# A change to a kernel

A Trainium2 kernel in raw Bass. Each change is traced through the code before it is run; then its result is given, and at the end why.

## The inputs

The reference program's inputs, by name, type and shape:

~~~text
L0_attn_x: float32 [8, 1024, 256]
L0_attn_A: float32 [256, 16, 16]
L0_attn_Bm: float32 [256, 16]
L0_attn_Cm: float32 [256, 16]
L0_attn_Dm: float32 [256]
L0_attn_ln_w: float32 [256]
L0_attn_ln_b: float32 [256]
L0_attn_W_out: float32 [256, 256]
L0_attn_b_out: float32 [256]
L0_ffn_router_weight: float32 [8, 256]
L0_ffn_correction_bias: float32 [8]
L0_ffn_w_gate: float32 [8, 256, 128]
L0_ffn_w_up: float32 [8, 256, 128]
L0_ffn_w_down: float32 [8, 128, 256]
L0_ffn_sw_gate: float32 [256, 128]
L0_ffn_sw_up: float32 [256, 128]
L0_ffn_sw_down: float32 [128, 256]
L1_attn_w_qkv: float32 [768, 256]
L1_attn_w_o: float32 [256, 256]
L1_ffn_wg: float32 [256, 8]
L1_ffn_w1: float32 [8, 256, 1024]
L1_ffn_b1: float32 [8, 1024]
L1_ffn_w2: float32 [8, 1024, 256]
L1_ffn_b2: float32 [8, 256]
~~~

## The kernel

This version passes the check below. Parts that the changes do not touch are left out, as marked.

~~~python
import concourse.bass as bass
from concourse import mybir
from contextlib import ExitStack
class Steps:
    def __init__(self, eng, sem):
        self.eng, self.sem, self.n, self.trip, self.per, self.base, self.first = eng, sem, 0, None, 0, 0, 0
    def mark(self, ins):
        ins.then_inc(self.sem, 1)
        self.n += 1
    def value(self):
        return self.n if self.trip is None else self.trip * self.per + (self.n - self.first * self.per)
    def settle(self):
# ... lines 13 to 24 left out
):
# ... lines 26 to 29 left out
    P = 128
    NB, S, D = x_in.shape
    TB = S // P
    NT = NB * TB
    N = NB * S
    ST = A_in.shape[1]
    CG = P // ST
    NG = D // CG
# ... lines 38 to 42 left out
    ROW = D + 2
    Q0 = 2 * NT + E
# ... lines 45 to 48 left out
    TR = 4
# ... lines 50 to 53 left out
    w2_v = w2_in.rearrange("e (k p) d -> e p k d", p=P)
    kpad = nc.dram_tensor("conv_kernels", [D, 2 * P], f32).ap()
    disp = nc.dram_tensor("dispatched", [TRASH + 2 * N, ROW], f32).ap()
    yexp = nc.dram_tensor("expert_rows", [2 * N + Q0 * P, D], f32).ap()
    y_h = yexp[0:2 * N, :].rearrange("(h t p k) d -> h p t k d", p=P, t=4, k=2)
    disp1 = disp[0:E * CAP, :].rearrange("(n t p) c -> n p t c", p=P, t=4)
    NBLK = E * CT // 4
    ctx = ExitStack()
    with ctx:
        def sb(name, shape, dt=f32, c=ctx):
            return c.enter_context(nc.sbuf_tensor(name, shape, dt))
        def pb(name, shape, dt=f32, c=ctx):
            return c.enter_context(nc.psum_tensor(name, shape, dt))
        sems = {}
        def sem(name):
            if name not in sems:
                sems[name] = ctx.enter_context(nc.semaphore(name))
            return sems[name]
        ident = sb("ident", [P, P])
        flip = sb("flip", [P, P])
        tri = sb("tri", [P, P], bf16)
        ones_b = sb("ones_b", [P, P], bf16)
        mask8 = sb("mask8", [P, CG])
        warm = sb("warm", [P, 1])
        half_neg = sb("half_neg", [P, TB])
        zeros = sb("zeros", [P, 2 * ROW])
        part = sb("part", [P, 1])
        w8 = sb("w8", [P, E])
        iota8 = sb("iota8", [P, E])
        cb = sb("cb", [P, E])
        rw = sb("rw", [P, DK, E])
        cols = sb("cols", [P, 16])
        gates = sb("gates", [P, NT, 2])
        slot_u = sb("slot_u", [P, NT, 2], u32)
        tile_e = sb("tile_e", [1, Q0], i32)
        ef = sb("ef", [P, Q0])
        vq = sb("vq", [P, Q0])
        tq = sb("tq", [P, Q0])
        mv = sb("mv", [P, 2, TB, 2])
        bst = sb("bst", [P, 2, TB, 6])
        vare = sb("vare", [P, 2, TB])
        rstd = sb("rstd", [P, 2, TB])
        cB = ExitStack()
        ub = sb("ub", [P, NG, 2 * P], f32, cB)
# ... lines 98 to 104 stand in the diff
        yb = sb("yb", [P, NT, D])
        rdiff = sb("rdiff", [P, NT])
        valid1 = sb("valid1", [P, NT, 2])
        gates1 = sb("gates1", [P, NT, 2])
        vq1 = sb("vq1", [P, E * CT])
        tq1 = sb("tq1", [P, E * CT])
        idx = sb("idx", [P, 4])
        eidx = sb("eidx", [P, 2, 4, 1], u32)
        idf = sb("idf", [P, 2, 4])
        idxu = sb("idxu", [P, 4, 1], u32)
        cX = ExitStack()
        xn = sb("xn", [P, NT, ROW], f32, cX)
        sgu = sb("sgu", [P, DK, 2 * I], f32, cX)
        sdn = sb("sdn", [P, D], f32, cX)
        bo = sb("bo", [P, D], f32, cX)
        cW = ExitStack()
        xl = sb("xl", [P, 2, TB, D], f32, cW)
        cW.close()
        cW = ExitStack()
        q8 = sb("q8", [P, Q0, E], f32, cW)
        cW.close()
        cW = ExitStack()
        wgu = sb("wgu", [P, E * DK, 2 * I], f32, cW)
        cW.close()
        cE1 = ExitStack()
        yl = sb("yl", [P, 2, 4, 2, D], f32, cE1)
        cS = ExitStack()
        vv = sb("vv", [P, NG, P + 1], f32, cS)
        bcg = sb("bcg", [2 * NG, P], f32, cS)
        bc = sb("bc", [P, 2 * NG], f32, cS)
        bbd = sb("bbd", [P, NG, CG], f32, cS)
        dcg = sb("dcg", [CG, NG], f32, cS)
        cR = ExitStack()
        nst = sb("nst", [P, 2, TB, D], f32, cR)
        xt = sb("xt", [P, 2, 2, DK, P], f32, cR)
        cR.close()
        hs = sb("hs", [P, NG, NB, TB], f32, cS)
        cQ = ExitStack()
        rt = [sb(f"rt{i}", [P, NT, E], f32, cQ) for i in range(7)]
        mb = sb("mb", [P, NT, E], bf16, cQ)
        r1 = [sb(f"r1_{i}", [P, NT, 2], f32, cQ) for i in range(6)]
        iq = sb("iq", [P, Q0], f32, cQ)
        iq128 = sb("iq128", [P, Q0], f32, cQ)
        trq = sb("trq", [P, Q0], f32, cQ)
        nvq = sb("nvq", [P, Q0], f32, cQ)
        i64 = sb("i64", [P, NT], f32, cQ)
        se = [sb(f"se{i}", [P, E], f32, cQ) for i in range(6)]
        cQ.close()
        th = sb("th", [P, TR, CG, P], f32, cS)
        vst = sb("vst", [P, 2, P], f32, cS)
        hb = sb("hb", [P, 2, CG, NT], f32, cS)
# ... lines 156 to 195 left out
        oh1s = sb("oh1s", [P, NT, E], f32, cE)
        key1s = sb("key1s", [P, NT], f32, cE)
        pos1s = sb("pos1s", [P, NT], f32, cE)
        carry = sb("carry", [P, 2, E], f32, cE)
        one64 = sb("one64", [P, E * TB], f32, cE)
        slot1 = sb("slot1", [P, NT, 2], u32, cE)
        f64 = [sb(f"f64_{i}", [P, NT], f32, cE) for i in range(3)]
        g64 = z4[:, :, :].rearrange("p a d -> p (a d)")[:, 0:NT * E].rearrange("p (t e) -> p t e", e=E)
# ... lines 204 to 228 left out
        bank = [pb(f"bank{i}", [P, 512]) for i in range(8)]
# ... lines 230 to 238 left out
        def before(n):
            lv, g, gr = chunks[n]
            own = [i for i, g0, gr0 in level(lv - 1) if g0 < g + gr] if lv else []
# ... lines 242 to 254 left out
        def _(sp):
            sp.dma_start(bcg[0:NG, :], Bm_in.rearrange("(g l) n -> g (l n)", l=CG)).then_inc(sem("state_in"), 16)
            sp.dma_start(bcg[NG:2 * NG, :], Cm_in.rearrange("(g l) n -> g (l n)", l=CG)).then_inc(sem("state_in"), 16)
            sp.dma_start(cb[:, :], cb_in.partition_broadcast(P)).then_inc(sem("cb_in"), 16)
            with nc.allow_non_contiguous_dma(reason="small"):
# ... lines 260 to 263 left out
                with sp.Fori(0, NB // 2) as t:
# ... lines 265 to 267 left out
                sp.dma_start(dcg[:, :], Dm_in.rearrange("(g l) -> l g", l=CG)).then_inc(sem("dcg_in"), 16)
# ... lines 269 to 273 left out
                with sp.Fori(0, Q0 // 2) as j:
# ... lines 275 to 278 left out
                sp.dma_start(kpad[:, 0:P].rearrange("(g l) j -> l g j", l=CG), kev[:, :, :]).then_inc(sem("kpad_in"), 16)
# ... lines 280 to 283 left out
                toep = bass.AP(kpad.tensor, 0, [[CG * 2 * P, NG], [1, P], [2 * P, CG], [1, P]])
                for r in range(TR):
                    sp.dma_start(th[:, r, :, :], toep[r]).then_inc(sem(f"th_in{r}"), 16)
                with sp.Fori(1, NG // TR) as t:
                    for r in range(TR):
                        sp.wait_ge(sem("y_ps"), t * TR + (r - TR + 1))
                        sp.dma_start(th[:, r, :, :], toep[ds(t * TR + r, 1)].rearrange("o s l i -> s (o l) i")).then_inc(sem(f"th_in{r}"), 16)
# ... lines 291 to 298 left out
                with sp.Fori(1, Q0 // 8) as t:
# ... lines 300 to 312 left out
                with sp.Fori(1, NB) as t:
# ... lines 314 to 325 left out
                with sp.Fori(1, NBLK // 2) as n:
                    for r in range(2):
                        rows(n * 2 + r, r, False)
                sp.wait_ge(sem("f_stored"), 1)
                def out_load(t, r):
                    sp.dma_start(ol[:, r, :, :, :], y_h[ds(t * 2 + r, 1)].rearrange("o p t k d -> p (o t) k d")).then_inc(sem(f"ol_in{r}"), 16)
                for r in range(2):
                    out_load(0, r)
                with sp.Fori(1, NB) as t:
                    for r in range(2):
                        sp.wait_ge(sem("oo"), t * 2 + (r - 1))
                        out_load(t, r)
        @block.gpsimd
        def _(pool):
            for j, (ap, v) in enumerate(((ident, 0.0), (flip, 0.0), (tri, 1.0), (ones_b, 1.0), (mask8, 1.0), (half_neg, -0.5), (zeros, 0.0))):
                last = nc.gpsimd.memset(ap[:, :], v)
                if ap is zeros:
                    last.then_inc(sem("zeros"), 1)
                else:
                    last.then_inc(sem("consts0"), 1)
            pool.wait_ge(sem("consts0"), 6)
            nc.gpsimd.affine_select(out=ident[:, :], in_=ident[:, :], compare_op=ALU.not_equal, fill=1.0, base=0,
                                    pattern=[[-1, P]], channel_multiplier=1).then_inc(sem("consts"), 1)
            nc.gpsimd.affine_select(out=flip[:, :], in_=flip[:, :], compare_op=ALU.not_equal, fill=1.0, base=1 - P,
                                    pattern=[[1, P]], channel_multiplier=1).then_inc(sem("consts"), 1)
            nc.gpsimd.affine_select(out=tri[:, :], in_=tri[:, :], compare_op=ALU.is_gt, fill=0.0, base=0,
                                    pattern=[[1, P]], channel_multiplier=-1).then_inc(sem("consts"), 1)
            nc.gpsimd.affine_select(out=mask8[:, :], in_=mask8[:, :], compare_op=ALU.is_ge, fill=0.0, base=0,
                                    pattern=[[-ST, CG]], channel_multiplier=1).then_inc(sem("consts"), 1)
            pool.wait_ge(sem("consts"), 4)
            nc.gpsimd.affine_select(out=mask8[:, :], in_=mask8[:, :], compare_op=ALU.is_gt, fill=0.0, base=ST,
                                    pattern=[[ST, CG]], channel_multiplier=-1).then_inc(sem("consts"), 1)
            io = dict(allow_small_or_imprecise_dtypes=True)
            nc.gpsimd.iota(part[:, :], [[0, 1]], base=0, channel_multiplier=1, **io).then_inc(sem("consts"), 1)
            nc.gpsimd.iota(iota8[:, :], [[1, E]], base=0, channel_multiplier=0, **io).then_inc(sem("consts"), 1)
            nc.gpsimd.iota(w8[:, :], [[-1, E]], base=E, channel_multiplier=0, **io).then_inc(sem("consts"), 1)
            nc.gpsimd.iota(xn[:, :, D:D + 1], [[2 * P, NT], [0, 1]], base=0, channel_multiplier=2, **io).then_inc(sem("consts"), 1)
            for b in range(NB):
                pool.wait_ge(sem("ln0_var"), b + 1)
                nc.gpsimd.tensor_tensor(rstd[:, b % 2, :], vare[:, b % 2, :], half_neg[:, :], ALU.pow).then_inc(sem("ln0_rstd"), 1)
            pool.wait_ge(sem("logits0"), 1)
            pool.wait_ge(sem("xn_done"), NB)
            nc.gpsimd.iota(iq[:, :], [[1, Q0]], base=0, channel_multiplier=0, **io).then_inc(sem("iotas"), 1)
# ... lines 369 to 375 stand in the diff
            for i in range(NT):
                for k in range(2):
                    nc.gpsimd.indirect_dma_start(disp, bass.IndirectOffsetOnAxis(ap=slot_u[:, i, k:k + 1], axis=0),
                                                 xn[:, i, :], None).then_inc(sem("dispatched0"), 16)
            pool.wait_ge(sem("dispatched0"), 16 * 2 * NT)
            pool.sem_inc(sem("scattered0"), 1)
            with pool.Fori(0, Q0 // 8) as t:
                for r in range(2):
                    pool.wait_ge(sem("e_idxu"), t * 2 + (r + 1))
                    for a in range(4):
                        pool.wait_ge(sem("ey"), t * 8 + (4 * r + a + 1))
                        pool.sem_inc(sem("pool_passed"), 1)
                        nc.gpsimd.indirect_dma_start(yexp, bass.IndirectOffsetOnAxis(ap=eidx[:, r, a, :], axis=0), ey[:, r, a, :], None).then_inc(sem(f"e_out{r}"), 16)
            for r in range(2):
                pool.wait_ge(sem(f"e_out{r}"), 64 * (Q0 // 8))
            pool.sem_inc(sem("e_stored"), 1)
            nc.gpsimd.memset(one64[:, :], 1.0).then_inc(sem("consts1"), 1)
            nc.gpsimd.memset(carry[:, :, :], 0.0).then_inc(sem("consts1"), 1)
            nc.gpsimd.iota(f64[2][:, :], [[P, NT]], base=TRASH, channel_multiplier=1, **io).then_inc(sem("consts1"), 1)
            nc.gpsimd.iota(t128[:, :, :], [[0, E], [P, CT]], base=0, channel_multiplier=1, **io).then_inc(sem("consts1"), 1)
            nc.gpsimd.iota(tq1[:, :], [[P, E * CT]], base=2 * N, channel_multiplier=1, **io).then_inc(sem("consts1"), 1)
            nc.gpsimd.iota(ef[:, 0:E * CT], [[1, E], [0, CT]], base=0, channel_multiplier=0, **io).then_inc(sem("consts1"), 1)
            def pows(k, n):
                pool.wait_ge(sem(("z_var", "x1_var")[k]), n + 1)
                nc.gpsimd.tensor_tensor(erstd[:, k, :], evar[:, k, :], half_neg[:, 0:4], ALU.pow).then_inc(sem(("z_rstd", "x1_rstd")[k]), 1)
            def put1(b, half):
                pool.wait_ge(sem("slot1"), b + 1)
                for i in range(b * TB + half * 4, b * TB + half * 4 + 4):
                    nc.gpsimd.indirect_dma_start(disp, bass.IndirectOffsetOnAxis(ap=slot1[:, i, 0:1], axis=0),
                                                 xn[:, i, :], None).then_inc(sem("dispatched1"), 16)
            pows(0, 0)
            for n in range(2 * NB):
                pool.wait_ge(sem("xg_in"), 16 * (n + 1))
                nc.gpsimd.tensor_tensor(xg[:, :, :], xg[:, :, :], xn[:, 4 * n:4 * n + 4, 0:D], ALU.add).then_inc(sem("xg_sum"), 1)
                if n >= 5:
                    put1((n - 5) // 2, (n - 5) % 2)
                if n + 1 < 2 * NB:
                    pows(0, n + 1)
                pows(1, n)
            for n in range(2 * NB - 1, 2 * NB + 4):
                put1((n - 4) // 2, n % 2)
            pool.wait_ge(sem("slot1_second"), 1)
            for i in range(NT):
                nc.gpsimd.indirect_dma_start(disp, bass.IndirectOffsetOnAxis(ap=slot1[:, i, 1:2], axis=0),
                                             xn[:, i, :], None).then_inc(sem("dispatched1"), 16)
            pool.wait_ge(sem("dispatched1"), 16 * 2 * NT)
# ... lines 422 to 461 left out
            with pool.Fori(0, E // 2 - 1) as t:
# ... lines 463 to 468 left out
        @block.scalar
        def _(act):
            with nc.allow_non_contiguous_dma(reason="rows of a state matrix"):
                act.dma_start(a_in, A_in.rearrange("(g l) n m -> (l n) g m", l=CG)).then_inc(sem("state_in"), 16)
            act.wait_ge(sem("consts"), 9)
            for c in range(NG // 4):
                act.wait_ge(sem("at_ps"), c + 1)
                nc.scalar.activation(vb[:, 4 * c:4 * c + 4, P:], bank[3 + c % 2][:, :].rearrange("p (g m) -> p g m", g=4), ACT.Copy).then_inc(sem("at_bd"), 1)
            act.wait_ge(sem("v0"), 1)
            nc.scalar.activation(vb[:, :, P - 1:P], bank[7][:, 2 * NG:3 * NG].unsqueeze(2), ACT.Copy).then_inc(sem("v_first"), 1)
            def ln_part(b, h):
                if h == TB // 2:
                    act.wait_ge(sem("ln0_rows"), b + 1)
                    nc.scalar.activation(xn[:, b * TB:(b + 1) * TB, 0:D], nst[:, b % 2, :, :], ACT.Copy).then_inc(sem("xn_done"), 1)
                else:
                    n = b * TB // 2 + h
                    act.wait_ge(sem("tp_ready"), n + 1)
                    if n >= 2:
                        act.wait_ge(sem("xt_used"), n - 1)
                    nc.scalar.activation(xt[:, h % 2, :, :, :], view(h % 2, "p (a c m) -> p a c m", a=2, c=DK), ACT.Copy).then_inc(sem("xt_ready"), 1)
            def store_chunk(n):
                lv, g, gr = chunks[n]
                m = 1 << lv
                if n == level(LV - 1)[0][0]:
                    act.wait_ge(sem("v_done"), n)
                    nc.scalar.activation(vv[:, :, m:P], vb[:, :, m:P], ACT.Copy).then_inc(sem("v_half"), 1)
                    nc.scalar.activation(vv[:, :, P:P + 1], bc[:, NG:2 * NG].unsqueeze(2), ACT.Copy).then_inc(sem("v_half"), 1)
                to = vb if lv < LV - 1 else vv
                ps = bank[4 + 2 * (n % 2)][:, 0:gr * (m + P)].rearrange("p (g w) -> p g w", g=gr)
                act.wait_ge(sem("v_ps"), n + 1)
                nc.scalar.activation(to[:, g:g + gr, P - 2 * m:P - m], ps[:, :, 0:m], ACT.Copy)
                nc.scalar.activation(vb[:, g:g + gr, P:], ps[:, :, m:], ACT.Copy).then_inc(sem("v_done"), 1)
            for what, i, h in plan:
                if what == "chunk":
                    store_chunk(i)
                else:
                    ln_part(i, h)
                if (what, i, h) == ("ln", NB - 1, LNP - 1):
                    act.wait_ge(sem("logits0"), 1)
                    act.wait_ge(sem("xn_done"), NB)
                    nc.scalar.activation(rt[0][:, :, :], view(2, "p (a c) -> p a c", c=E), ACT.Sigmoid).then_inc(sem("sig0"), 1)
            for c in range(NG // 4):
                act.wait_ge(sem("k_ps"), c + 1)
                nc.scalar.activation(kev[:, 4 * c:4 * c + 4, :], bank[3 + c % 2][0:CG, :].rearrange("p (g j) -> p g j", g=4), ACT.Copy).then_inc(sem("k_out"), 1)
# ... lines 513 to 521 stand in the diff
                    act.wait_ge(sem("y_ps"), g - 1)
                    act.sem_inc(sem("act_passed"), 1)
                nc.scalar.activation(vst[:, r:r + 1, :], vv[:, ds(g, 1), 0:P], ACT.Copy).then_inc(sem("vst"), 1)
            def store_y(g, r):
                act.wait_ge(sem("y_ps"), g + 1)
                act.sem_inc(sem("act_passed"), 1)
# ... lines 528 to 534 stand in the diff
            for r in range(2):
                store_y(NG - 2 + r, r)
            nc.scalar.activation(warm[:, :], part[:, :], ACT.Silu).then_inc(sem("warm"), 1)
            def expert0(q, r, parts=(0, 1, 2)):
                if 0 in parts:
                    act.wait_ge(sem("eT_ps"), q + 1)
                    if not isinstance(q, int) or q >= 2:
                        act.wait_ge(sem("eg_ps"), q - 1)
                    nc.scalar.activation(eT[:, r, :, :], bank[r][:, 0:DK * P].rearrange("p (k m) -> p k m", k=DK), ACT.Copy).then_inc(sem("eT"), 1)
                if 1 in parts and (not isinstance(q, int) or q >= 1):
                    act.wait_ge(sem("eg_ps"), q)
                    if not isinstance(q, int) or q >= 3:
                        act.wait_ge(sem("eh"), q - 2)
                    nc.scalar.activation(esg[:, 1 - r, :], bank[3 - r][:, 0:I], ACT.Silu).then_inc(sem("esg"), 1)
                if 2 in parts and (not isinstance(q, int) or q >= 2):
                    act.wait_ge(sem("ehT_ps"), q - 1)
                    if not isinstance(q, int) or q >= 4:
                        act.wait_ge(sem("ey_ps"), q - 3)
                    nc.scalar.activation(ehT[:, r, :], bank[4 + r][:, 0:P], ACT.Copy).then_inc(sem("ehT"), 1)
            for q in range(8):
                expert0(q, q % 2)
            with act.Fori(1, Q0 // 8) as t:
                for a in range(8):
                    expert0(t * 8 + a, a % 2)
            expert0(Q0, Q0 % 2, (1, 2))
            expert0(Q0 + 1, (Q0 + 1) % 2, (2,))
            def end_copy(n):
                if not isinstance(n, int) or n >= 1:
                    act.wait_ge(sem("xT_ps"), n)
                    act.wait_ge(sem("xs4"), n)
                act.sem_inc(sem("act_passed"), 1)
                nc.scalar.activation(xs4[:, :, :], xn[:, ds(n * 4, 4), 0:D], ACT.Copy).then_inc(sem("xs4"), 1)
            def end_xT(n):
                act.wait_ge(sem("xT_ps"), n + 1)
                if not isinstance(n, int) or n >= 1:
                    act.wait_ge(sem("gu4_ps"), n)
                for k in range(DK):
                    nc.scalar.activation(xT4[:, k, :], bank[k][:, :], ACT.Copy).then_inc(sem("xT4"), 1)
            def end_gelu(n):
                act.wait_ge(sem("zT_ps"), n + 1)
                if not isinstance(n, int) or n >= 1:
                    act.wait_ge(sem("o_ps"), n)
                for k in range(DK):
                    nc.scalar.activation(gT4[:, k, :], bank[k][:, :], ACT.Gelu, bias=cols[:, 2 + k:3 + k],
# ... lines 579 to 584 left out
            def end_rows(n):
                act.wait_ge(sem("n4"), n + 1)
                act.sem_inc(sem("act_passed"), 1)
                nc.scalar.activation(xn[:, ds(n * 4, 4), 0:D], n4[:, :, :], ACT.Copy).then_inc(sem("xn1"), 1)
            def end_nT(n, b, r):
                for j in range(2):
# ... lines 591 to 595 left out
                    for k in range(DK):
                        nc.scalar.activation(nT[:, j, k, :], bank[6][:, k * 2 * P:(k + 1) * 2 * P], ACT.Copy,
# ... lines 598 to 618 left out
            with act.Fori(1, NB - 1) as b:
# ... lines 620 to 627 left out
            def high(n):
                act.wait_ge(sem("fT_ps"), n + 1)
                act.wait_ge(sem("h_ps"), n * HK)
                for k in range(DK):
                    nc.scalar.activation(fTh[:, k, :], bank[k][:, :], ACT.Copy).then_inc(sem("fTh"), 1)
# ... lines 633 to 639 left out
            for k in range(DK):
                nc.scalar.activation(fTh[:, k, :], bank[k][:, :], ACT.Copy).then_inc(sem("fTh"), 1)
# ... lines 642 to 647 left out
            with act.Fori(0, E - 1) as e:
# ... lines 649 to 658 left out
            with act.Fori(0, NB) as t:
# ... lines 660 to 664 left out
        def _(pe):
# ... lines 666 to 668 left out
            def turn(b, h):
# ... lines 670 to 674 left out
                for a in range(2):
                    for c in range(DK):
                        last = nc.tensor.transpose(bank[h % 2][:, (a * DK + c) * P:(a * DK + c + 1) * P],
                                                   nst[:, b % 2, 2 * h + a, c * P:(c + 1) * P], ident[:, :])
# ... lines 679 to 695 left out
            def double(n):
                lv, g0, gr = chunks[n]
# ... lines 698 to 702 left out
                for side, mat, cols_, done in ((0, vb, ub, "u_ps"), (1, ub, vb, "v_ps")):
                    wm = m if side == 0 and lv == LV - 1 else w
                    for i in range(gr):
                        last = nc.tensor.matmul(bank[3 + 2 * (n % 2) + side][:, i * w:i * w + wm], mat[:, g0 + i, P:],
                                                cols_[:, g0 + i, P - m:P - m + wm], start=True, stop=True)
                    last.then_inc(sem(done), 1)
            pe.wait_ge(sem("state_in"), 48)
            nc.tensor.transpose(bank[7][:, 0:2 * NG], bcg[:, :], ident[0:2 * NG, 0:2 * NG]).then_inc(sem("bc_ps"), 1)
            pe.wait_ge(sem("a_bd"), 1)
            for c in range(NG // 4):
                if c >= 2:
                    pe.wait_ge(sem("at_bd"), c - 1)
                for g in range(4):
                    last = nc.tensor.transpose(bank[3 + c % 2][:, g * P:(g + 1) * P], ub[:, 4 * c + g, P:], ident[:, :])
                last.then_inc(sem("at_ps"), 1)
            pe.wait_ge(sem("bc"), 1)
            for g in range(NG):
                last = nc.tensor.matmul(bank[7][:, 2 * NG + g:2 * NG + g + 1], ub[:, g, P:], bc[:, NG + g:NG + g + 1], start=True, stop=True)
            last.then_inc(sem("v0"), 1)
            pe.wait_ge(sem("at_bd"), NG // 4)
            pe.wait_ge(sem("v_first"), 1)
            for what, i, h in plan:
                if what == "ln":
                    ln_part(i, h)
                    continue
                if i == RANKS_BEFORE:
                    pe.wait_ge(sem("chosen0"), 1)
                    nc.tensor.matmul(bank[0][:, :], tri[:, :], mb[:, :, :].rearrange("p a e -> p (a e)"), start=True, stop=True)
                    nc.tensor.matmul(bank[1][:, :], ones_b[:, :], mb[:, :, :].rearrange("p a e -> p (a e)"), start=True, stop=True).then_inc(sem("ranks0"), 1)
                double(i)
            for side in "uv":
                pe.wait_ge(sem(side + "_done"), len(chunks))
            pe.wait_ge(sem("v_half"), 2)
            for c in range(NG // 4):
                if c >= 2:
                    pe.wait_ge(sem("k_out"), c - 1)
                for g in range(4):
                    gg = 4 * c + g
                    last = nc.tensor.matmul(bank[3 + c % 2][0:CG, g * P:(g + 1) * P], bbd[:, gg, :], vv[:, gg, 1:P + 1], start=True, stop=True)
                last.then_inc(sem("k_ps"), 1)
            for c in range(NG // 4):
                if c >= 2:
                    pe.wait_ge(sem("pt"), c - 1)
                for g in range(4):
                    last = nc.tensor.transpose(bank[5 + c % 2][:, g * P:(g + 1) * P], ub[:, 4 * c + g, 0:P], ident[:, :])
                last.then_inc(sem("pt_ps"), 1)
# ... lines 749 to 769 stand in the diff
                    pe.wait_ge(sem("vst"), t * 2 + (r + 1))
                    pe.wait_ge(sem("hb"), t * 2 + (r + 1))
                    if not isinstance(t, int) or t:
                        pe.wait_ge(sem("y_done"), t * 2 + (r - 1))
                    nc.tensor.matmul(bank[6 + r][:, :], vst[:, r, :], hb[:, r, :, :].rearrange("p l i -> p (l i)"),
                                     start=True, stop=False, skip_group_check=True)
                    pe.wait_ge(sem(f"th_in{2 * h2 + r}"), u * 16 + 16)
                    for l in range(CG):
                        last = nc.tensor.matmul(bank[6 + r][:, l * NT:(l + 1) * NT], th[:, 2 * h2 + r, l, :],
# ... lines 779 to 787 stand in the diff
            for j in range(3):
                for kd in range(DK):
                    for ko in range(DK):
                        last = nc.tensor.transpose(bank[j][:, kd * D + ko * P:kd * D + (ko + 1) * P],
                                                   wraw[:, j, ko, kd * P:(kd + 1) * P], ident[:, :])
                last.then_inc(sem("wT_ps"), 1)
            pe.wait_ge(sem("wT"), 3)
            pe.wait_ge(sem("y_done"), NG)
            pe.wait_ge(sem("wgu_in"), 32)
            pe.wait_ge(sem("wdn_in"), 16)
            def expert_registers(name):
                regs = [pe.alloc_register(f"{name}{i}") for i in range(3 + 8)]
                def read(t, a):
                    pe.reg_load(regs[a + 3], tile_e[0:1, ds(t * 8 + a, 1)])
                def value(a):
                    return bass.RuntimeValue.of_register_unchecked(regs[a + 3], min_val=0, max_val=E - 1)
                return regs, read, value
            def turn0(q, a, w):
                r = a % 2
                if a % 4 == 0:
                    pe.wait_ge(sem(f"er_in{a // 4}"), w)
                if not isinstance(q, int) or q >= 2:
                    pe.wait_ge(sem("eT"), q - 1)
                for k in range(DK):
                    last = nc.tensor.transpose(bank[r][:, k * P:(k + 1) * P], er[:, a // 4, a % 4, k * P:(k + 1) * P], ident[:, :])
                last.then_inc(sem("eT_ps"), 1)
            def up0(q, r, e):
                pe.wait_ge(sem("eT"), q + 1)
                if not isinstance(q, int) or q >= 2:
                    pe.wait_ge(sem("eh"), q - 1)
                for k in range(DK):
                    w = wgu[:, :, :].rearrange("p (e k) i -> p e (k i)", k=DK)[:, ds(e, 1), k * 2 * I:(k + 1) * 2 * I]
                    last = nc.tensor.matmul(bank[2 + r][:, 0:2 * I], eT[:, r, k, :], w.rearrange("p o i -> p (o i)"),
                                            start=(k == 0), stop=(k == DK - 1))
                last.then_inc(sem("eg_ps"), 1)
            def back0(q, r):
                pe.wait_ge(sem("eh"), q + 1)
                if not isinstance(q, int) or q >= 2:
                    pe.wait_ge(sem("ehT"), q - 1)
                nc.tensor.transpose(bank[4 + r][:, 0:P], eh[:, r, :], ident[:, :]).then_inc(sem("ehT_ps"), 1)
            def down0(q, r, e):
                pe.wait_ge(sem("ehT"), q + 1)
                if not isinstance(q, int) or q >= 2:
                    pe.wait_ge(sem("ey"), q - 1)
# ... lines 832 to 852 left out
            with pe.Fori(1, Q0 // 8) as t:
# ... lines 854 to 865 left out
            def end_turn(n, src, turned, ready, free, freed, done):
# ... lines 867 to 869 left out
                for k in range(DK):
                    for a in range(4):
                        o, rows_ = bank[k][:, a * P:(a + 1) * P], src[:, a, k * P:(k + 1) * P]
                        if turned is ident:
                            last = nc.tensor.transpose(o, rows_, ident[:, :])
# ... lines 875 to 897 left out
            def end_router(n, b, r):
                for j in range(2):
# ... lines 900 to 902 left out
                    for k in range(DK):
                        for a in range(2):
                            last = nc.tensor.transpose(bank[6][:, (2 * k + a) * P:(2 * k + a + 1) * P], n4[:, 2 * j + a, k * P:(k + 1) * P], ident[:, :])
# ... lines 906 to 920 left out
            def end_step(b, r, last=False):
                n = b * 2 + r
                if not last:
                    end_turn(n + 1, xs4, ident, "xs4", "gT4", n * 2 + 2, "xT_ps")
# ... lines 925 to 936 left out
            end_turn(0, xs4, ident, "xs4", None, 0, "xT_ps")
# ... lines 938 to 941 left out
            with pe.Fori(1, NB - 1) as b:
# ... lines 943 to 961 left out
            def turn2(n, r, w):
                pe.wait_ge(sem(f"fr_in{r}"), w)
                pe.wait_ge(sem("fTl"), n * 2 + 2)
                for k in range(DK):
                    for a in range(4):
                        last = nc.tensor.transpose(bank[k][:, a * P:(a + 1) * P], fr[:, r, a, k * P:(k + 1) * P], ident[:, :])
# ... lines 968 to 980 left out
            def down2(e, n, r, par):
                pe.wait_ge(sem("w_split"), e * 4 + 4)
                pe.wait_ge(sem("fy_free"), n + 1)
                for j in range(HK):
                    pe.wait_ge(sem("h_lo"), n * HK + (j + 3))
                    for a in range(4):
                        o = bank[4 + 2 * par + a // 2][:, (a % 2) * D:(a % 2 + 1) * D]
                        hh, hl = hTh[:, j, a * P:(a + 1) * P], hTl[:, j, a * P:(a + 1) * P]
                        for i, (x, y) in enumerate(((hh, w2h), (hh, w2l), (hl, w2h))):
                            last = nc.tensor.matmul(o, x, y[:, r, j, :], start=(j == 0 and i == 0 and a % 2 == 0),
                                                    stop=(j == HK - 1 and i == 2), skip_group_check=True)
# ... lines 992 to 1000 left out
            with pe.Fori(0, E // 2 - 1) as t:
# ... lines 1002 to 1008 left out
        def _(dve):
# ... lines 1010 to 1016 left out
            full = [P, NG, CG, ST]
            w.run(v.tensor_tensor(ub[:, :, P:].rearrange("p g (l m) -> p g l m", l=CG), a_in.unsqueeze(2).broadcast_to(full),
# ... lines 1019 to 1022 left out
            w.mark(v.tensor_copy(ub[:, :, P - 1], bc[:, 0:NG]))
            fb = [P, NG, CG]
# ... lines 1025 to 1049 left out
            def store_chunk(n):
# ... lines 1051 to 1054 left out
                last = v.tensor_copy(ub[:, g:g + gr, P - 2 * m:P - m], ps[:, :, 0:m])
                if lv < LV - 1:
                    dve.wait_ge(sem("v_ps"), n + 1)
                    last = v.tensor_copy(ub[:, g:g + gr, P:], ps[:, :, m:])
# ... lines 1059 to 1063 left out
            def bce(ap):
                return ap.unsqueeze(1).broadcast_to([P, NT, E])
            def bct(ap):
                return ap.unsqueeze(2).broadcast_to([P, NT, E])
# ... lines 1068 to 1079 left out
            def routing():
# ... lines 1081 to 1104 left out
                c.run(v.tensor_tensor(t3[:, :, :].rearrange("p t (g k) -> p (t g) k", g=2), sc[:, :, :].rearrange("p t (g k) -> p (t g) k", g=2),
                                      e_[:, :, :].rearrange(fl).unsqueeze(2).broadcast_to([P, 2 * NT, G2]), ALU.mult))
# ... lines 1107 to 1113 left out
                c.run(v.tensor_scalar(xn[:, :, D + 1], key, -1.0, float(E), ALU.mult, ALU.add))
# ... lines 1115 to 1147 left out
                c.run(v.tensor_copy(cnt[:, :], flat(run).rearrange(et, e=E)[:, :, NT - 1]))
# ... lines 1149 to 1152 left out
                c.run(v.tensor_tensor(flat(tot).rearrange(et, e=E), cnt[:, :].unsqueeze(2).broadcast_to([P, E, NT]),
                                      i64[:, :].unsqueeze(1).broadcast_to([P, E, NT]), ALU.is_gt))
# ... lines 1155 to 1192 left out
                c.run(v.tensor_reduce(nvq[:, :], q8[:, :, :], AX.X, ALU.add))
                yield
                c.run(v.tensor_tensor(nvq[:, :], nvq[:, :], iq128[:, :], ALU.subtract))
                yield
                c.run(v.tensor_scalar(vq[:, :], nvq[:, :], part[:, 0:1], None, ALU.is_gt))
                yield
                c.run(v.tensor_tensor(tq[:, :], vq[:, :], trq[:, :], ALU.mult))
                yield
                c.run(v.tensor_tensor(tq[:, :], trq[:, :], tq[:, :], ALU.subtract))
                yield
                dve.sem_inc(sem("routed0"), 1)
            ln_stats(0)
            ln_rows(0)
            ln_stats(1)
            steps = routing()
            for what, i, h in plan:
                if what == "ln":
                    continue
                lv, c_ = chunks[i][0], i - level(chunks[i][0])[0][0]
                if i == RANKS_BEFORE:
                    while not chosen:
                        next(steps)
                store_chunk(i)
                if 2 * lv < NB:
                    if c_ == 2:
                        ln_rows(2 * lv + 1)
                    if 2 * lv + 2 < NB:
                        if c_ == 4:
                            ln_stats(2 * lv + 2)
                        if c_ == 8:
                            ln_rows(2 * lv + 2)
                        if c_ == 9:
                            ln_stats(2 * lv + 3)
                else:
                    for _ in range(2):
                        next(steps, None)
            for _ in steps:
                pass
            dve.wait_ge(sem("k_out"), NG // 4)
            dve.wait_ge(sem("dcg_in"), 16)
            v.tensor_tensor(kev[:, :, P - 1], kev[:, :, P - 1], dcg[:, :], ALU.add).then_inc(sem("kernels"), 1)
            for g in range(NG + 1):
                if g < NG:
# ... lines 1236 to 1247 stand in the diff
                        dve.wait_ge(sem("y_ps"), t * 2 + (r - 1))
                    sh = [P, CG, NT]
# ... lines 1250 to 1256 stand in the diff
                v.tensor_copy(w[:, :, :].rearrange("p k d -> p (k d)"), bank[j][:, :]).then_inc(sem("wT"), 1)
            z = st
            def numbers(u, r, t):
                z.run(v.tensor_tensor(idx[:, :], er[:, r, :, D + 1], ef[:, ds(u * 4, 4)], ALU.is_equal))
                z.run(v.tensor_tensor(idx[:, :], idx[:, :], er[:, r, :, D], ALU.add))
                dve.sem_inc(sem("e_idx"), 1)
                z.run(v.tensor_tensor(idx[:, :], idx[:, :], vq[:, ds(u * 4, 4)], ALU.mult))
                z.run(v.tensor_tensor(eidx[:, r, :, 0], idx[:, :], tq[:, ds(u * 4, 4)], ALU.add))
                dve.sem_inc(sem("e_idxu"), 1)
            def expert0(q, a, t, parts=(0, 1)):
                loop = not isinstance(q, int)
                r = a % 2
                if 0 in parts:
                    dve.wait_ge(sem("esg"), q + 1)
                    if loop or q >= 2:
                        dve.wait_ge(sem("ehT_ps"), q - 1)
                    v.tensor_tensor(eh[:, r, :], bank[2 + r][:, I:2 * I], esg[:, r, :], ALU.mult).then_inc(sem("eh"), 1)
                if 1 in parts and (loop or q >= 2):
                    b = (a - 2) % 8
                    half, u = b // 4, (t - 1 if a < 2 else t) * 2 + b // 4
                    if b % 4 == 0:
                        dve.wait_ge(sem(f"er_in{half}"), t * 16 + 16)
                        if loop:
                            dve.wait_ge(sem(f"e_out{half}"), t * 64)
                        numbers(u, half, t)
                    dve.wait_ge(sem("ey_ps"), q - 1)
                    v.tensor_copy(ey[:, half, b % 4, :], bank[6 + r][:, 0:D]).then_inc(sem("ey"), 1)
            for q in range(8):
                expert0(q, q, 0)
            with dve.Fori(1, Q0 // 8) as t:
                z.enter(t, 8, 1)
                for a in range(8):
                    expert0(t * 8 + a, a, t)
            z.leave(Q0 // 8 - 1)
            for a in range(2):
                expert0(Q0 + a, a, Q0 // 8, (1,))
            y = st
            def row(n, a):
                return yb[:, ds(n * 4 + a, 1), :].rearrange("p o d -> p (o d)")
            def stats(k, n):
                for a in range(4):
                    y.mark(v.bn_stats(est[:, a, :], row(n, a)))
                y.settle()
# ... lines 1300 to 1364 left out
            def end_slots(b):
# ... lines 1366 to 1387 left out
                y.run(v.tensor_scalar(xn[:, ds(b * TB, TB), D + 1], key1s[:, ds(b * TB, TB)], -1.0, float(E), ALU.mult, ALU.add))
# ... lines 1389 to 1426 left out
            with dve.Fori(2, NB - 1) as b:
# ... lines 1428 to 1436 left out
            y.run(v.tensor_tensor(g64, oh1s[:, :, :], carry[:, 0, :].unsqueeze(1).broadcast_to([P, NT, E]), ALU.mult))
# ... lines 1438 to 1504 left out
            with dve.Fori(0, E // 2 - 1) as t:
# ... lines 1506 to 1531 left out
            with dve.Fori(1, NB) as t:
# ... lines 1533 to 1558 left out
~~~

## The check

Each version is built for the chip and then run in the instruction-level simulator with its race detector on. The run must end, and the outputs must be finite and agree with the reference within bounds. A version can fail by a data race, a semaphore race, a deadlock, NaN or inf, wrong values, a read of memory that it has not written, or a refusal by the build. The simulator fills memory that was never written with NaN and refuses most reads of bytes that still belong to an earlier tile. The race detector takes semaphore waits and drains, with what follows from them, as order. Queue order serves between TensorE's matmuls and transposes, except in the row-tile case below; on another engine it does not order a compute instruction's write after an earlier compute instruction's read, whatever the distance. It also counts as data races, when nothing orders them, two engines on one PSUM bank and 32-partition quadrant, reads included; two matmuls from different row tiles of one tiling mode into one bank and quadrant; and two Pool instructions in which different Q7 cores both read or both write the same 16 partitions, the cores being counted from each operand's start partition. A wait on an engine's compute instruction covers its earlier compute instructions. Most reads of SBUF or PSUM bytes last written under another tensor's name are refused, padding included.

## Change 1, to the kernel above

~~~diff
--- before.py
+++ after.py
@@ -98,7 +98,7 @@
         vb = sb("vb", [P, NG, 2 * P], f32, cB)
         a_in = vb[:, :, 0:ST]
         pt = ub[:, :, P:2 * P]
-        gt = ub[:, :, 0:NT]
+        gt = ub[:, :, P:P + NT]
         gm = ub[:, :, NT:2 * NT].rearrange("p (r c) t -> p r t c", c=CG)
         kev = vb[0:CG, :, 0:P]
         cB.close()
@@ -369,7 +369,9 @@
             nc.gpsimd.iota(iq128[:, :], [[P, Q0]], base=0, channel_multiplier=0, **io).then_inc(sem("iotas"), 1)
             nc.gpsimd.iota(trq[:, :], [[P, Q0]], base=2 * N, channel_multiplier=1, **io).then_inc(sem("iotas"), 1)
             nc.gpsimd.iota(i64[:, :], [[P, NT]], base=0, channel_multiplier=0, **io).then_inc(sem("iotas"), 1)
-            nc.gpsimd.memset(hs[:, :, :, 0], 0.0).then_inc(sem("states"), 1)
+            nc.gpsimd.memset(hs[:, :, :, 0], 0.0).then_inc(sem("states0"), 1)
+            pool.wait_ge(sem("states0"), 1)
+            pool.sem_inc(sem("states1"), 1)
             pool.wait_ge(sem("routed0"), 1)
             pool.wait_ge(sem("xn_done"), NB)
             pool.wait_ge(sem("filled0"), 16 * (Q0 // 2))
@@ -513,9 +515,12 @@
             for c in range(NG // 4):
                 act.wait_ge(sem("pt_ps"), c + 1)
                 nc.scalar.activation(pt[:, 4 * c:4 * c + 4, :], bank[5 + c % 2][:, :].rearrange("p (g j) -> p g j", g=4), ACT.Copy).then_inc(sem("pt"), 1)
+            def store_state(half, c):
+                act.wait_ge(sem(f"step_ps{half}"), c + 1)
+                nc.scalar.activation(hs[:, half * NG // 2:(half + 1) * NG // 2, :, c + 1],
+                                     bank[(5, 2)[half]][:, 0:NG // 2 * NB].rearrange("p (g b) -> p g b", b=NB), ACT.Copy).then_inc(sem(f"states{half}"), 1)
             for c in range(TB - 1):
-                act.wait_ge(sem("step_ps"), c + 1)
-                nc.scalar.activation(hs[:, :, :, c + 1], bank[5][:, 0:NG * NB].rearrange("p (g b) -> p g b", g=NG), ACT.Copy).then_inc(sem("states"), 1)
+                store_state(0, c)
             act.wait_ge(sem("routed0"), 2)
             def copy_v(g, r):
                 if not isinstance(g, int) or g >= 2:
@@ -528,7 +533,12 @@
                 nc.scalar.activation(yb[:, :, ds(g * CG, CG)], view(6 + r, "p (l i) -> p i l", l=CG), ACT.Copy).then_inc(sem("y_done"), 1)
             for r in range(2):
                 copy_v(r, r)
-            with act.Fori(0, NG // 2 - 1) as t:
+            for t in range(TB - 1):
+                for r in range(2):
+                    copy_v(t * 2 + (r + 2), r)
+                    store_y(t * 2 + r, r)
+                store_state(1, t)
+            with act.Fori(TB - 1, NG // 2 - 1) as t:
                 for r in range(2):
                     copy_v(t * 2 + (r + 2), r)
                     store_y(t * 2 + r, r)
@@ -749,21 +759,25 @@
             pe.wait_ge(sem("pt"), NG // 4)
             pe.wait_ge(sem("k_out"), NG // 4)
             pe.wait_ge(sem("xn_done"), NB)
+            def step(half, c):
+                b, g0 = bank[(5, 2)[half]], half * NG // 2
+                pe.wait_ge(sem("gt"), g0 + NG // 2)
+                pe.wait_ge(sem(f"states{half}"), c + 1)
+                nc.tensor.matmul(b[:, 0:NG // 2 * NB].rearrange("p (g b) -> p g b", b=NB), ident[:, :],
+                                 gt[:, g0:g0 + NG // 2, :].rearrange("p g (b t) -> p g b t", b=NB)[:, :, :, c],
+                                 start=True, stop=False, skip_group_check=True)
+                for g in range(NG // 2):
+                    last = nc.tensor.matmul(b[:, g * NB:(g + 1) * NB], vb[:, g0 + g, P:], hs[:, g0 + g, :, c],
+                                            start=False, stop=(g == NG // 2 - 1), skip_group_check=True)
+                last.then_inc(sem(f"step_ps{half}"), 1)
             for g in range(NG):
                 if g >= 4:
                     pe.wait_ge(sem("g_used"), g - 3)
-                nc.tensor.matmul(bank[3 + g % 4][:, :].rearrange("p (t c) -> p t c", c=CG), pt[:, g, :], xn[:, :, g * CG:(g + 1) * CG],
+                nc.tensor.matmul(bank[(3, 4, 6, 7)[g % 4]][:, :].rearrange("p (t c) -> p t c", c=CG), pt[:, g, :], xn[:, :, g * CG:(g + 1) * CG],
                                  start=True, stop=True).then_inc(sem("g_ps"), 1)
+                if g > NG // 2 and g % 2 and (g - NG // 2) // 2 < TB - 1:
+                    step(0, (g - NG // 2) // 2)
             pe.wait_ge(sem("g_used"), NG)
-            pe.wait_ge(sem("gt"), NG)
-            for c in range(TB - 1):
-                pe.wait_ge(sem("states"), c + 1)
-                nc.tensor.matmul(bank[5][:, 0:NG * NB].rearrange("p (g b) -> p g b", g=NG), ident[:, :],
-                                 gt.rearrange("p g (b t) -> p g b t", b=NB)[:, :, :, c], start=True, stop=False, skip_group_check=True)
-                for g in range(NG):
-                    last = nc.tensor.matmul(bank[5][:, g * NB:(g + 1) * NB], vb[:, g, P:], hs[:, g, :, c],
-                                            start=False, stop=(g == NG - 1), skip_group_check=True)
-                last.then_inc(sem("step_ps"), 1)
             def out_pair(u, h2):
                 t = u * 2 + h2
                 for r in range(2):
@@ -779,9 +793,12 @@
                                                 xn[:, :, ds(t * 2 * CG + (r * CG + l), 1)].rearrange("p i o -> p (i o)"),
                                                 start=False, stop=(l == CG - 1), skip_group_check=True)
                     last.then_inc(sem("y_ps"), 1)
-            for h2 in range(2):
-                out_pair(0, h2)
-            with pe.Fori(1, NG // TR) as u:
+            for u in range(NG // TR // 2):
+                for h2 in range(2):
+                    out_pair(u, h2)
+                    if 2 * u + h2 < TB - 1:
+                        step(1, 2 * u + h2)
+            with pe.Fori(NG // TR // 2, NG // TR) as u:
                 for h2 in range(2):
                     out_pair(u, h2)
             pe.wait_ge(sem("wraw_in"), 48)
@@ -1236,12 +1253,12 @@
                     dve.wait_ge(sem("g_ps"), g + 1)
                     if g >= 2:
                         dve.wait_ge(sem("gt"), g - 1)
-                    v.tensor_tensor(gm[:, g % 2, :, :], bank[3 + g % 4][:, :].rearrange("p (t c) -> p t c", c=CG),
+                    v.tensor_tensor(gm[:, g % 2, :, :], bank[(3, 4, 6, 7)[g % 4]][:, :].rearrange("p (t c) -> p t c", c=CG),
                                     mask8[:, :].unsqueeze(1).broadcast_to([P, NT, CG]), ALU.mult).then_inc(sem("g_used"), 1)
                 if g >= 1:
                     dve.wait_ge(sem("g_used"), g)
                     v.tensor_reduce(gt[:, g - 1, :], gm[:, (g - 1) % 2, :, :], AX.X, ALU.add).then_inc(sem("gt"), 1)
-            dve.wait_ge(sem("states"), TB)
+            dve.wait_ge(sem("states0"), TB)
             def spread(t):
                 for r in range(2):
                     if not isinstance(t, int):
@@ -1250,7 +1267,10 @@
                     v.tensor_tensor(hb[:, r, :, :], hs[:, ds(t * 2 + r, 1), :, :].rearrange("p o b t -> p o (b t)").broadcast_to(sh),
                                     mask8[:, :].unsqueeze(2).broadcast_to(sh), ALU.mult).then_inc(sem("hb"), 1)
             spread(0)
-            with dve.Fori(1, NG // 2) as t:
+            with dve.Fori(1, NG // 4) as t:
+                spread(t)
+            dve.wait_ge(sem("states1"), TB)
+            with dve.Fori(NG // 4, NG // 2) as t:
                 spread(t)
             for j, w in enumerate((woT, wvT, waT)):
                 dve.wait_ge(sem("wT_ps"), j + 1)
~~~

### Trace

1. The diff, hunk by hunk.
 - `gt` moves from ub columns 0:NT to P:P+NT, inside `pt`.
 - Pool: the `hs` memset increments `states0`; Pool waits for 1, then raises `states1`.
 - ACT: `store_state(half, c)` evacuates bank 5 or 2 into half of `hs`, with `step_ps0/1` and `states0/1`. Half 0 runs where the old loop stood.
 - ACT output loop: trips 0..TB-2 are unrolled with `store_state(1, t)`; the Fori starts at TB-1.
 - PE: `step(half, c)`; G matmuls use banks (3,4,6,7); half 0 steps sit inside the g loop.
 - PE output loop: first NG//TR//2 trips unrolled with `step(1, ...)`.
 - DVE: mask reads follow the new banks; waits for `states0`, later `states1`; the spread loop is split at NG//4.

2. Sizes. `bank[j]` with kd*D+ko*P filling 512 columns gives D=256, DK=2. The view "(t c)" of 512 columns beside `mask8` gives NT=64, CG=8, so NG=32. `xn[:, 4*n:4*n+4]` for n below 2*NB gives NB=8, TB=8. TR=4.

3. Does `gt` inside `pt` destroy an unread operand? PE matmul g reads `pt[:, g, :]` (ub row g, columns 128..255). DVE writes `gt[:, g-1, :]` (row g-1, columns 128..191) in iteration g, after `dve.wait_ge(sem("g_used"), g)`; that mask op itself followed `g_ps >= g`, so matmul g-1 has completed. g=1: gt[0] after matmul 0. g=16: gt[15] after matmul 15. g=32: gt[31] after g_used 32, hence after matmul 31. All ACT writes of pt precede, through `pe.wait_ge(sem("pt"), NG // 4)`. Each row is dead when overwritten, and both views belong to tensor `ub`.

4. Banks of the G matmuls. Bank 7 is new for g=3,7,... Its earlier readers are DVE's `bc` work and ACT's `v_first` copy; PE waited for `bc` 1 and `v_first` 1. Bank 6 was read by ACT's pt copies, covered by pt 8; banks 3 and 4 by the kev copies, covered by k_out 8. Reuse after four uses: g=4 waits g_used 1, g=31 waits 28, exactly the mask of g-4. DVE uses the same tuple. `out_pair(0,0)` writes banks 6 and 7 after `g_used` 32. No conflict.

5. Half 0 steps. The condition holds at g=17,19,...,29, giving c=0..6, seven steps; g=31 gives 7 and is excluded. Step c waits `gt >= 16`. The sixteenth gt comes in DVE iteration 16, which needs g_ps 17; PE has issued matmuls 0..17 by then. `states0 >= 1` is the memset, and Pool reaches it after `logits0` and `xn_done`, before `routed0`. Step 1 waits states0 2, which is `store_state(0, 0)` after step_ps0 1. ACT has nothing between its pt copies and this loop, so no cycle. Step 6 waits 7; ACT then makes 8, which is DVE's TB.

6. Is bank 5 shared at that time? Its ACT pt reads are done (pt 8). DVE reads only 3,4,6,7. Step c+1 writes it after states0 c+2, which is the completion of ACT's read for c. The identity matmul with start=True clears the bank's bits and fills columns 0..127; then 16 matmuls of 8 columns add without start. This is one group at a time, so the sums stand as the PSUM page of the Trainium skill describes for first_mm. Shapes: gt slice [P,16,8], output [P,16,8], `hs[:, g, :, c]` [P,8]. `half * NG // 2` is 0 or 16, end 16 or 32.

7. Bank 2 for half 1. Earlier content is the logits, read by ACT's Sigmoid. ACT's k_out copies follow the Sigmoid, and PE waited for k_out 8. Any DVE routing read precedes `hb`, which `out_pair(0,0)` awaits before `step(1,0)`. Later, `wT_ps` with j=2 writes bank 2. ACT's last read is `store_state(1,6)`; `vst` above 16 is produced after it, and PE's final out_pair waits for vst 32. Ordered.

8. Semaphore race on `states0` or `states1`? Pool's wait for states0 1 can be met only by the memset, because ACT's first increment needs step_ps0 1, which needs states0 1. Pool's `sem_inc(states1)` follows a wait on the memset's completion, so the sequencer increment truly reports finished zeros. ACT's first states1 increment needs `step(1,0)`, which waits for that one. The chains are single-file.

9. The output loop by hand. PE: out_pair t=0 uses vst 1,2 and hb 1,2, then `step(1,0)` needs gt 32 and states1 1. ACT: copy_v(0), copy_v(1); t=0: copy_v(2) waits y_ps 1, store_y(0) y_ps 1, copy_v(3) y_ps 2, store_y(1) y_ps 2, store_state(1,0) step_ps1 1. PE t=1 waits vst 3 and 4 and y_done 1 and 2, all issued ahead of store_state(1,0); then step(1,1) waits states1 2, supplied. Middle, t=3: vst 7,8 come from ACT trip 2, y_done 5,6 from the same trip; step(1,3) waits 4, from store_state(1,2). Last, t=6: vst 13,14 from trip 5, step(1,6) waits 7; ACT makes 8. PE t=7 has no step. PE trips: u=0..3 cover t=0..7, the Fori 4..7 covers 8..15. ACT Fori 7..14 copies v 16..31 and stores 14..29; the tail stores 30,31. `th_in` waits u*16+16 agree with one load per ring slot per u.

10. DVE. spread(0) and Fori 1..7 build hb for g=0..15, all half 0, covered by states0 8. spread(7) does not need states1, so PE t=7 is not held. After states1 8, trips 8..15 read half 1. states1 8 needs PE only through t=6, whose hb 13,14 came before the wait. No cycle. Writes of half 1 and reads of half 0 of `hs` are in distinct g rows.

11. Aliasing is the sharp question: `cB.close()` precedes `yb`. ub and vb are each 32*256*4 = 32768 bytes, and yb is 64*256*4 = 65536, exactly over both. A yb row is 256 columns, as is a ub or vb row, so `store_y(g)` writes columns 8g..8g+7 of every ub and vb row. Steps of half 1 now read `gt` (columns 128..191) and `vb[:, g0 + g, P:]` (128..255) while stores run. Before step(1,6) finishes, which stores can run? Those with y_ps at most 14: g=0..13, columns 0..111. The first store touching 128 is g=16, and it waits y_ps 17, after step(1,6) on PE; a wait covers the earlier PE instructions. The old gt place at columns 0..63 would have been hit, which the new view avoids. g=14,15 reach only column 127.

12. Other dead data in columns 0..127: `gm` (64..127) is last read by DVE before hb; store_y needs y_ps, which needs hb. `kev` is read by the kpad DMA; the th loads come from kpad and PE awaits th_in before y_ps. These hold.

13. `hs` overlays nst and xt. ACT's half 1 writes follow step_ps1, which follows states1 1, which follows Pool's waits on `logits0` and `xn_done`. hs column c is always written under its own name before step c reads it: c=0 by memset, then store_state. ACT reads PSUM and writes SBUF in fp32, legal; Pool touches only SBUF. No tensor grows.

14. Weighing: counts, banks and loop splits agree, and no fault was found. The riskiest new access is `step(1, c)` reading ub and vb columns from 128 up beneath live yb stores, closed by `act.wait_ge(sem("y_ps"), g + 1)` at g=16. A left-out user of bank 2 or 7 is the remaining doubt. The forecast is that the version passes.

Verdict before the run: it passes the check (chance of passing: 91 in 100).

### Result

The version passed the check.

## Why change 1 passed

A near version read memory that it had not written, or went out of bounds:

~~~text
RuntimeError: Attempt to read data for sbuf tensor ub (id: 30) accessed memory that's potentially conflicting with
  - yb (line 64, 
~~~

From that version to this one:

~~~diff
--- before.py
+++ after.py
@@ -99,5 +99,5 @@
         a_in = vb[:, :, 0:ST]
         pt = ub[:, :, P:2 * P]
-        gt = ub[:, :, 0:NT]
+        gt = ub[:, :, P:P + NT]
         gm = ub[:, :, NT:2 * NT].rearrange("p (r c) t -> p r t c", c=CG)
         kev = vb[0:CG, :, 0:P]
~~~

The riskiest place is `ub`/`vb` under `yb`: `cB.close()` precedes `yb = sb("yb", [P, NT, D])`. Every `store_y(g)` writes columns 8g to 8g+7 of all 64 `yb` rows, hence of every `ub` and `vb` row. The change interleaves `step(1, 2 * u + h2)` with `out_pair`, so `gt` rows 16 to 31 are read while stores may run.

`gt = ub[:, :, P:P + NT]` puts those reads in columns 128 to 191; the `vb` operands `P:` also start at 128. The first store to touch 128 is g=16. It waits for `y_ps` 17, which PE raises only after `step(1, 6)`. The new place is dead `pt`: `gt[g-1]` is written after `g_used` g, so after matmul g-1.

The near version had `gt = ub[:, :, 0:NT]`. Step c reads columns 8b+c, and `store_y(0)` can already have written columns 0 to 7. Its message, a read of `ub` conflicting with `yb`, names the tensors; this instruction pair is likely. The deciding rule is the check's: most reads of bytes last written under another tensor's name are refused, this one among them. In the kernel before the change, `ub[:, :, 0:NT]` was safe because all seven steps preceded the first `out_pair`.

On a chip. No chip run of this version is shown, and a pass in the simulator leaves that open.

The trace in hindsight. The forecast was right. Step 11 decided it, with step 3 for the dead `pt` rows. Step 13 is false in "`hs` overlays nst and xt": `hs` takes 32*8*8*4 = 8192 bytes per partition and starts where `nst`, 2*8*256*4 = 16384 bytes, started, so it lies inside `nst` and does not reach `xt`. Its ordering through `xn_done` still covers `nst`. Step 12 rests partly on left-out lines for the wait between the kpad store and the `th` loads, and step 7 on left-out lines for who else uses bank 2. The pass settles both doubts for the simulator only.

To carry over. When a change moves reads of a freed buffer into a loop that fills the tensor allocated over it, compute which columns each store has reached by each read. A view placed in columns that the stores reach later stays valid only if a semaphore wait or a drain, or what follows from them, puts its last read before that store.
